# A change to a kernel

A Trainium2 kernel in Tile for eight cores. Each change is traced through the code before it is run; then its result is given, and at the end why.

## The inputs

From the reference program:

~~~python
kernel_name = 'mk_perceiver_d1_seqx_r4_2c4d3d'
~~~

The reference program's inputs, by name, type and shape, before any split over the cores:

~~~text
x: bfloat16 [32, 64, 256]
ctx_1024: bfloat16 [32, 1601, 256]
fside_1x16xSxS2_0: bfloat16 [1, 16, 64, 1601]
L0_xattn_wq: bfloat16 [256, 16, 16]
L0_xattn_bq: bfloat16 [16, 16]
L0_xattn_wk: bfloat16 [256, 16, 16]
L0_xattn_bk: bfloat16 [16, 16]
L0_xattn_wv: bfloat16 [256, 16, 16]
L0_xattn_bv: bfloat16 [16, 16]
L0_xattn_wo: bfloat16 [16, 16, 256]
L0_xattn_bo: bfloat16 [256]
L0_attn_Wq: bfloat16 [256, 2048]
L0_attn_Wk: bfloat16 [256, 256]
L0_attn_Wv: bfloat16 [256, 256]
L0_attn_Wg: bfloat16 [256, 96]
L0_attn_Wo: bfloat16 [2048, 256]
L0_ffn_W_router: bfloat16 [256, 8]
L0_ffn_b_router: bfloat16 [8]
L0_ffn_W1: bfloat16 [8, 256, 1024]
L0_ffn_b1: bfloat16 [8, 1024]
L0_ffn_W2: bfloat16 [8, 1024, 256]
L0_ffn_b2: bfloat16 [8, 256]
~~~

## The kernel

This version passes the check below.

~~~python
import contextlib
import numpy as np
import ml_dtypes
from concourse import bass, mybir
BF = mybir.dt.bfloat16
F32 = mybir.dt.float32
ACT = mybir.ActivationFunctionType
ALU = mybir.AluOpType
AX = mybir.AxisListType
NB = 4
S = 64
D = 256
LK = 1601
NKT = 13
KEYS0 = [k * 128 for k in range(12)] + [LK - 128]
EPS = 1e-5
NRING = 5
FILL = [3900] * 7 + [2500] * 9 + [2200] * 12
def input_shard_spec():
    every = ("core_a", "core_b", "hbm")
    return {"x": (every, None, None), "ctx_1024": (every, None, None)}
def _constants():
    ident = np.eye(128, dtype=np.float32)
    r = np.arange(128)
    qmask = np.stack([((r % 64) // 16 == hh) * 0.25 for hh in range(4)], 1)
    em = np.stack([((r // 16) % 2 == e) * 1.0 for e in range(2)], 1)
    tail = (r >= 128 - (LK - 1536)).astype(np.float32)[:, None]
    key, b = r % 64, r // 64
    q = np.arange(64)
    cm = np.zeros((128, 2, 64), np.float32)
    for bb in range(2):
        cm[:, bb, :] = (b[:, None] == bb) & (q[None, :] >= key[:, None])
    mean = np.stack([(b == bb) / 64.0 for bb in range(2)], 1)
    sel = np.zeros((128, 2, 2, 128), np.float32)
    for bb in range(2):
        for rr in range(2):
            sel[63 + 64 * bb, bb, rr, 64 * rr : 64 * rr + 64] = 1.0
    cols = np.concatenate([qmask, em, tail], 1).astype(np.float32)
    big = np.concatenate(
        [ident, cm.reshape(128, -1), mean, sel.reshape(128, -1)], 1
    ).astype(ml_dtypes.bfloat16)
    return cols, big
def kernel(tc, ins, outs):
    nc = tc.nc
    PE, ACTE, DVE, POOL, SP = nc.tensor, nc.scalar, nc.vector, nc.gpsimd, nc.sync
    out = outs[0]
    x_d = ins["x"].rearrange("b s d -> (b s) d")
    ctx_d = ins["ctx_1024"]
    bias_d = ins["fside_1x16xSxS2_0"].rearrange("o h q k -> (o h q) k")
    cols_np, big_np = _constants()
    cols_d = nc.inline_tensor(cols_np, name="kc_cols")
    big_d = nc.inline_tensor(big_np, name="kc_big")
    with contextlib.ExitStack() as st:
        cp = st.enter_context(tc.sbuf_pool(name="consts", bufs=1))
        wp = st.enter_context(tc.sbuf_pool(name="work", bufs=2))
        lgp = st.enter_context(tc.psum_pool(name="lgp", bufs=4))
        avp = st.enter_context(tc.psum_pool(name="avp", bufs=1))
        pp = st.enter_context(tc.psum_pool(name="pp", bufs=3))
        st.enter_context(tc.manual_schedule(engines={mybir.EngineType.PE, mybir.EngineType.Activation, mybir.EngineType.DVE, mybir.EngineType.Pool}))
        def ppt(shape, dt=F32):
            return pp.tile(shape, dt, name="pp_t", tag="pp")
        def wide(shape, dt=F32):
            return lgp.tile(shape, dt, name="lg", tag="lg")
        def wload(name, ap, shape, eng=SP):
            t = cp.tile(shape, BF, name=name)
            eng.dma_start(out=t[:], in_=ap)
            return t
        def w2d(n):
            a = ins[n]
            return a.rearrange("d h k -> d (h k)") if len(a.shape) == 3 else a
        def tpm(n):
            return w2d(n).rearrange("(t p) m -> p t m", p=128)
        ctxT = {}
        def load_ctx(b):
            t = wp.tile([128, 2, NKT * 128], BF, name="ctxT", tag="ctxT")
            SP.dma_start_transpose(out=t[:, :, 0:1536], in_=ctx_d[b, 0:1536, :])
            SP.dma_start_transpose(out=t[:, :, 1536:1664], in_=ctx_d[b, LK - 128 : LK, :])
            ctxT[b] = t
        big = cp.tile([128, big_np.shape[1]], BF, name="big")
        x_sb = cp.tile([128, 2, D], BF, name="x_sb")
        cols = cp.tile([128, cols_np.shape[1]], F32, name="cols")
        eb = cp.tile([128, NKT, 1024], BF, name="eb", tag="eb")
        SP.dma_start(out=x_sb[:, 0], in_=x_d[0:128, :])
        SP.dma_start(out=big[:, 0:128], in_=big_d[:, 0:128])
        w0 = wp.tile([128, 8, 256], BF, name="w0", tag="aon", bufs=1)
        wk0, wq0 = w0[:, 0:2], w0[:, 2:4]
        ACTE.dma_start(out=wk0, in_=tpm("L0_xattn_wk"))
        ACTE.dma_start(out=wq0, in_=tpm("L0_xattn_wq"))
        wv = wload("wv", tpm("L0_xattn_wv"), [128, 2, 256], ACTE)
        ACTE.dma_start(out=x_sb[:, 1], in_=x_d[128:256, :])
        ctxT[0] = wp.tile([128, 2, NKT * 128], BF, name="ctxT", tag="ctxT")
        SP.dma_start_transpose(out=ctxT[0][:, :, 0:512], in_=ctx_d[0, 0:512, :])
        ident = big[:, 0:128]
        cmask = big[:, 128:256].rearrange("p (b q) -> p b q", b=2)
        meanc = big[:, 256:258]
        selc = big[:, 258:770].rearrange("p (b r m) -> p b r m", b=2, r=2)
        stage = cp.tile([70, 128], BF, name="stage")
        POOL.dma_start(out=stage[0:64, :], in_=ins["L0_ffn_b1"].rearrange("e (c p) -> (e c) p", p=128))
        for i, n in enumerate(("L0_xattn_bk", "L0_xattn_bq")):
            v = ins[n].rearrange("(g c h) k -> c g (h k)", g=2, c=2)
            POOL.dma_start(
                out=stage[64 + 2 * i : 66 + 2 * i, :].rearrange("c (g r) -> c g r", g=2), in_=v
            )
        POOL.dma_start(out=stage[68:70, :], in_=ins["L0_xattn_bv"].rearrange("(a h) k -> a (h k)", a=2))
        POOL.dma_start(out=cols[:], in_=cols_d[:, :])
        def load_bias(k, n):
            k0 = KEYS0[k]
            SP.dma_start_transpose(out=eb[:, k : k + n, :], in_=bias_d[:, k0 : k0 + 128 * n])
        load_bias(0, 2)
        SP.dma_start_transpose(out=ctxT[0][:, :, 512:1536], in_=ctx_d[0, 512:1536, :])
        SP.dma_start_transpose(out=ctxT[0][:, :, 1536:1664], in_=ctx_d[0, LK - 128 : LK, :])
        load_bias(2, 4)
        load_ctx(1)
        SP.dma_start(out=big[:, 128:], in_=big_d[:, 128:])
        load_bias(6, 6)
        load_bias(12, 1)
        wo = wload("wo", ins["L0_xattn_wo"].rearrange("(a h) k f -> (h k) a f", a=2), [128, 2, 256])
        bo = wload("bo", ins["L0_xattn_bo"].rearrange("(o f) -> o f", o=1), [1, 256])
        load_ctx(2)
        aWk = wload("aWk", tpm("L0_attn_Wk"), [128, 2, 256])
        aWv = wload("aWv", tpm("L0_attn_Wv"), [128, 2, 256])
        aWg = wload("aWg", tpm("L0_attn_Wg"), [128, 2, 96])
        aWq = wload("aWq", tpm("L0_attn_Wq"), [128, 2, 2048])
        aWo = wload("aWo", ins["L0_attn_Wo"].rearrange("(m p) f -> p m f", p=128), [128, 16, 256])
        fWr = wload("fWr", tpm("L0_ffn_W_router"), [128, 2, 8])
        fbr = wload("fbr", ins["L0_ffn_b_router"].rearrange("(o f) -> o f", o=1), [1, 8])
        fb2 = wload("fb2", ins["L0_ffn_b2"][:, :], [8, 256])
        load_ctx(3)
        w1_v = ins["L0_ffn_W1"].rearrange("e (t p) f -> e p t f", p=128)
        w2_v = ins["L0_ffn_W2"].rearrange("e (c p) f -> e p c f", p=128)
        Wt = {}
        def load_expert(key, e):
            w1 = wp.tile([128, 2, 1024], BF, name="W1", tag="W1", bufs=NRING)
            w2 = wp.tile([128, 8, 256], BF, name="W2", tag="W2", bufs=NRING)
            SP.dma_start(out=w1[:], in_=w1_v[e])
            SP.dma_start(out=w2[:], in_=w2_v[e])
            Wt[key] = (w1, w2)
        for e in range(NRING):
            load_expert((0, e), e)
        ones = cp.tile([128, 128], BF, name="ones")
        DVE.memset(ones[:], 1.0)
        epsc = cp.tile([128, 2], F32, name="epsc")
        DVE.memset(epsc[:, 0:1], EPS)
        DVE.memset(epsc[:, 1:2], -0.5)
        wk = cp.tile([128, 2, 2, 128], BF, name="wk")
        wq = cp.tile([128, 2, 2, 128], BF, name="wq")
        def permute(dst, src):
            for t in range(2):
                DVE.tensor_copy(
                    dst[:, t].rearrange("p c (g r) -> p c g r", g=2),
                    src[:, t].rearrange("p (g c r) -> p c g r", g=2, c=2))
        bcol = cp.tile([128, 70], F32, name="bcol")
        b1c = lambda e, c: bcol[:, e * 8 + c : e * 8 + c + 1]
        bkc = lambda c: bcol[:, 64 + c : 65 + c]
        bqc = lambda c: bcol[:, 66 + c : 67 + c]
        bvc = lambda c: bcol[:, 68 + c : 69 + c]
        tailm = cols[:, 6:7]
        def layernorm(xt, name):
            stt = wp.tile([128, 6], F32, name=name + "s", tag="ln_s")
            mv = wp.tile([128, 2], F32, name=name + "m", tag="ln_m")
            DVE.bn_stats(stt[:], xt)
            DVE.bn_aggr(mv[:], stt[:])
            ln = wp.tile([128, 2], F32, name=name + "l", tag="ln_l")
            POOL.tensor_tensor(ln[:, 0:1], mv[:, 1:2], epsc[:, 0:1], ALU.add)
            POOL.tensor_tensor(ln[:, 1:2], ln[:, 0:1], epsc[:, 1:2], ALU.pow)
            return mv[:, 0:1], ln[:, 1:2]
        def to_T(xn, name):
            tp = ppt([128, 2, 128], BF)
            for t in range(2):
                PE.transpose(tp[:, t, :], xn[:, 128 * t : 128 * t + 128], ident)
            r = wp.tile([128, 2, 128], BF, name=name, tag="xnT")
            DVE.tensor_copy(r[:], tp[:])
            return r
        def constants():
            stp = ppt([128, 70], BF)
            PE.transpose(stp[:], stage[:], ident[0:70, 0:70])
            DVE.tensor_copy(bcol[:], stp[:])
        Qb = cp.tile([128, 2, 4, 4, 64], BF, name="Qb")
        def normed(h):
            mean, rstd = layernorm(x_sb[:, h, :], "ln1")
            xn = wp.tile([128, D], BF, name="xn1", tag="xn")
            DVE.tensor_scalar(xn[:], x_sb[:, h, :], mean, rstd, ALU.subtract, ALU.mult)
            return xn
        def queries(h, xn):
            xnT = to_T(xn, "xn1T")
            for c in range(2):
                qp = ppt([128, 128])
                for t in range(2):
                    PE.matmul(qp[:], lhsT=wq[:, t, c], rhs=xnT[:, t, :], start=t == 0, stop=t == 1)
                for hh in range(4):
                    DVE.tensor_scalar(
                        Qb[:, c, 2 * h : 2 * h + 2, hh, :],
                        qp[:].rearrange("p (b q) -> p b q", b=2),
                        bqc(c), cols[:, hh : hh + 1], ALU.add, ALU.mult,
                    )
        def exp_bias(k):
            ACTE.activation(eb[:, k, :], eb[:, k, :], ACT.Exp, accum_out=gsum[:, k : k + 1])
        gok = cp.tile([128, 128], F32, name="gok")
        POOL.memset(gok[:], 1.0)
        grec = cp.tile([128, 2, 32], F32, name="grec")
        gsum = cp.tile([128, NKT], F32, name="gsum")
        gcnt = cp.tile([128, NKT], F32, name="gcnt")
        gone = cp.tile([128, 1024], BF, name="gone")
        def bias_floor(k):
            DVE.tensor_scalar(gone[:], eb[:, k, :], 1e-18, None, ALU.is_ge, ALU.add, accum_out=gcnt[:, k : k + 1])
        def in_range(dst, src, lo, hi, tag):
            t = wp.tile(list(src.shape), F32, name="gt_" + tag, tag="gt_" + tag, bufs=1)
            POOL.tensor_scalar(t[:], src, lo, None, ALU.is_ge)
            POOL.tensor_tensor(dst, dst, t[:], ALU.mult)
            POOL.tensor_scalar(t[:], src, hi, None, ALU.is_le)
            POOL.tensor_tensor(dst, dst, t[:], ALU.mult)
        def unsafe_flag():
            gf = cp.tile([128, 64], F32, name="gf")
            POOL.memset(gf[:], 1.0)
            in_range(gf[:], grec[:].rearrange("p h n -> p (h n)"), 1e-18, 1e12, "r")
            in_range(gf[:, 0:NKT], gsum[:], 0.0, 1e18, "s")
            gl = cp.tile([128, 4], F32, name="gl")
            DVE.tensor_reduce(gl[:, 0:1], gcnt[:], AX.X, ALU.min)
            DVE.tensor_scalar(gl[:, 0:1], gl[:, 0:1], 1023.5, None, ALU.is_ge)
            DVE.tensor_reduce(gl[:, 1:2], gf[:], AX.X, ALU.min)
            DVE.tensor_reduce(gl[:, 2:3], gok[:], AX.X, ALU.min)
            DVE.tensor_tensor(gl[:, 1:2], gl[:, 1:2], gl[:, 2:3], ALU.mult)
            gb = cp.tile([128, 1], BF, name="gb")
            DVE.tensor_tensor(gb[:], gl[:, 0:1], gl[:, 1:2], ALU.mult)
            fp = ppt([1, 1])
            PE.matmul(fp[:], lhsT=gb[:], rhs=ones[:, 0:1], start=True, stop=True)
            fl = cp.tile([1, 1], mybir.dt.int32, name="fl")
            DVE.tensor_scalar(fl[:], fp[:], 127.5, None, ALU.is_lt)
            return nc.values_load(fl[0:1, 0:1], min_val=0, max_val=1,
                                  skip_runtime_bounds_check_because="a comparison gives 0 or 1")
        ctxo = cp.tile([128, 2, 2, NB, 64], BF, name="ctxo")
        KTs, Vs, projected = {}, {}, {}
        def project(b):
            cT = ctxT[b]
            KT = wp.tile([128, 2, NKT * 128], BF, name="KT", tag="KT", bufs=3)
            V = wp.tile([128, NKT, 256], BF, name="V", tag="V", bufs=3)
            KTs[b], Vs[b] = KT, V
            projected[b] = 0
            for n0 in range(0, NKT * 128, 512):
                n = min(512, NKT * 128 - n0)
                for c in range(2):
                    kp = ppt([128, 512])
                    for t in range(2):
                        PE.matmul(
                            kp[:, :n], lhsT=wk[:, t, c], rhs=cT[:, t, n0 : n0 + n],
                            start=t == 0, stop=t == 1,
                        )
                    if live["act"]:
                        ACTE.activation(KT[:, c, n0 : n0 + n], kp[:, :n], ACT.Identity, bias=bkc(c))
                    else:
                        DVE.tensor_scalar(KT[:, c, n0 : n0 + n], kp[:, :n], bkc(c), None, ALU.add)
                    yield 2 * n
                for k in range(n0 // 128, (n0 + n) // 128, 2):
                    m = min(2, NKT - k)
                    vp = ppt([128, 2, 256])
                    for j in range(m):
                        for t in range(2):
                            PE.matmul(
                                vp[:, j, :], lhsT=cT[:, t, (k + j) * 128 : (k + j + 1) * 128],
                                rhs=wv[:, t, :], start=t == 0, stop=t == 1,
                            )
                    if live["act"]:
                        ACTE.activation(V[:, k : k + m, :], vp[:, :m, :], ACT.Copy)
                    else:
                        DVE.tensor_copy(V[:, k : k + m, :], vp[:, :m, :])
                    projected[b] = k + m
                    yield 512 * m
        def logits(b, k):
            KT = KTs[b]
            lg = [wide([128, 512]) for _ in range(2)]
            for c in range(2):
                for g in range(2):
                    PE.matmul(
                        lg[g][:, 256 * c : 256 * c + 256],
                        lhsT=KT[64 * g : 64 * g + 64, c, k * 128 : k * 128 + 128],
                        rhs=Qb[64 * g : 64 * g + 64, c, b, :, :],
                        start=True, stop=True,
                    )
            E_t = wp.tile([128, 1024], BF, name="E_t", tag="E", bufs=6)
            for g in range(2):
                ACTE.activation(E_t[:, 512 * g : 512 * g + 512], lg[g][:], ACT.Exp)
            return E_t
        def biased(b, k, E_t):
            eng = POOL if k % 4 == 0 and k < NKT - 1 else DVE
            if k == NKT - 1:
                DVE.scalar_tensor_tensor(E_t[:], E_t[:], tailm, eb[:, k, :], ALU.mult, ALU.mult)
            else:
                eng.tensor_tensor(E_t[:], E_t[:], eb[:, k, :], ALU.mult)
            if (k % 4 == 2 or k == NKT - 1) and floors:
                bias_floor(floors.pop(0))
        avs = {}
        floors = list(range(NKT))
        later = []
        def weighted(b, k, E_t):
            V = Vs[b]
            P_t = E_t[:].rearrange("p (a i n) -> p a i n", a=2, i=4)
            if k == 0:
                avs[b] = avp.tile([128, 2, 2, 2, 64], F32, name="av", tag="av")
            av = avs[b]
            for a in range(2):
                for i in range(4):
                    PE.matmul(
                        av[32 * i : 32 * i + 32, 0, a],
                        lhsT=V[:, k, (4 * a + i) * 32 : (4 * a + i) * 32 + 32],
                        rhs=P_t[:, a, i, :],
                        start=(k == 0 and a == 0), stop=k == NKT - 1, skip_group_check=True,
                    )
            for i in range(4):
                PE.matmul(
                    av[32 * i : 32 * i + 32, 1],
                    lhsT=ones[:, 0:32], rhs=P_t[:, :, i, :],
                    start=False, stop=k == NKT - 1, skip_group_check=True,
                )
            if k < NKT - 1:
                return
            sel = {}
            for j in (1, 0):
                sel[j] = wp.tile([128, 2, 64], F32, name="u", tag=f"u{j}", bufs=1)
                DVE.tensor_scalar(sel[j][:], av[:, j, :, 1, :], cols[:, 5:6], None, ALU.mult)
            for j in (1, 0):
                DVE.scalar_tensor_tensor(sel[j][:], av[:, j, :, 0, :], cols[:, 4:5], sel[j][:],
                                         ALU.mult, ALU.add)
            den, num = sel[1], sel[0]
            in_range(gok[:], den[:].rearrange("p a q -> p (a q)"), 1e-12, 1e18, "d")
            def finish():
                eng = DVE if b == NB - 1 else POOL
                DVE.reciprocal(den[:], den[:])
                yield
                eng.tensor_tensor(num[:], num[:], den[:], ALU.mult)
                for a in range(2):
                    eng.tensor_scalar(num[:, a], num[:, a], bvc(a), None, ALU.add)
                yield
                eng.tensor_copy(ctxo[:, 0, :, b, :], num[:])
                eng.tensor_tensor(ctxo[:, 1, :, b, :], num[:], ctxo[:, 0, :, b, :], ALU.subtract)
            later.append(finish())
        x1 = cp.tile([128, 2, D], F32, name="x1")
        x2 = cp.tile([128, 2, D], F32, name="x2")
        def attn(h, big_psum):
            alloc = wide if big_psum else ppt
            op = ppt([128, 256])
            for a in range(2):
                for j in range(2):
                    PE.matmul(
                        op[:], lhsT=ctxo[:, j, a, 2 * h : 2 * h + 2, :].rearrange("p b q -> p (b q)"),
                        rhs=wo[:, a, :], start=a == 0 and j == 0, stop=False,
                    )
            PE.matmul(op[:], lhsT=ones[0:1, :], rhs=bo[:], start=False, stop=True)
            DVE.tensor_tensor(x1[:, h, :], op[:], x_sb[:, h, :], ALU.add)
            mean, rstd = layernorm(x1[:, h, :], "ln2")
            xn = wp.tile([128, D], BF, name="xn2", tag="xn")
            DVE.tensor_scalar(xn[:], x1[:, h, :], mean, rstd, ALU.subtract, ALU.mult)
            yield 1280
            for _ in range(2):
                yield -1 if h == 0 else 0
            xT = to_T(xn, "xn2T")
            yield 256
            kp = ppt([128, 4, 128])
            for v in range(4):
                for t in range(2):
                    for r in range(2):
                        PE.matmul(kp[64 * r : 64 * r + 64, v, :], lhsT=aWk[:, t, 64 * v : 64 * v + 64],
                                  rhs=xT[:, t, :], start=t == 0, stop=t == 1)
            kT = wp.tile([128, 4, 128], BF, name="akT", tag="akT")
            DVE.tensor_copy(kT[:], kp[:])
            yield 1024
            vp = ppt([128, 512])
            for t in range(2):
                PE.matmul(vp[:, 0:256], lhsT=xT[:, t, :], rhs=aWv[:, t, :], start=t == 0, stop=t == 1)
            for t in range(2):
                PE.matmul(vp[:, 256:352], lhsT=xT[:, t, :], rhs=aWg[:, t, :], start=t == 0, stop=t == 1)
            Vx = wp.tile([128, 4, 65], BF, name="aVx", tag="aVx")
            DVE.memset(Vx[:, :, 64:65], 1.0)
            DVE.tensor_copy(Vx[:, :, 0:64], vp[:, 0:256].rearrange("p (v d) -> p v d", v=4))
            ez = wp.tile([128, 96], F32, name="ez", tag="ez")
            ACTE.activation(ez[:], vp[:, 256:352], ACT.Exp, scale=-1.0)
            DVE.tensor_scalar(ez[:], ez[:], 1.0, None, ALU.add)
            gt = wp.tile([128, 96], F32, name="gt", tag="gt")
            DVE.reciprocal(gt[:], ez[:])
            g3 = gt[:].rearrange("p (h j) -> p h j", j=3)
            gs = wp.tile([128, 32], F32, name="gs", tag="gs")
            DVE.tensor_tensor(gs[:], g3[:, :, 1], g3[:, :, 2], ALU.add)
            gc = wp.tile([128, 16, 2], BF, name="gc", tag="gc")
            DVE.tensor_copy(gc[:].rearrange("p m r -> p (m r)"), g3[:, :, 0])
            yield 700
            qT = wp.tile([128, 16, 128], BF, name="aqT", tag="aqT", bufs=1)
            for m0 in range(0, 16, 4):
                qp = alloc([128, 4, 128])
                for i in range(4):
                    for t in range(2):
                        PE.matmul(qp[:, i, :], lhsT=aWq[:, t, 128 * (m0 + i) : 128 * (m0 + i) + 128],
                                  rhs=xT[:, t, :], start=t == 0, stop=t == 1)
                if m0 // 4 % 2:
                    ACTE.activation(qT[:, m0 : m0 + 4, :], qp[:], ACT.Copy, scale=0.125)
                else:
                    DVE.tensor_scalar(qT[:, m0 : m0 + 4, :], qp[:], 0.125, None, ALU.mult)
                yield 1024
            pT = wp.tile([128, 4, 8, 2, 64], BF, name="apT", tag="apT", bufs=1)
            def scores(sc, c, r):
                for v in (2 * c, 2 * c + 1):
                    for b in range(2):
                        PE.matmul(
                            sc[64 * b : 64 * b + 64, 256 * (v % 2) : 256 * (v % 2) + 256],
                            lhsT=kT[64 * r : 64 * r + 64, v, 64 * b : 64 * b + 64],
                            rhs=qT[64 * r : 64 * r + 64, 4 * v : 4 * v + 4, 64 * b : 64 * b + 64],
                            start=True, stop=True,
                        )
            for c in range(2):
                sc = [alloc([128, 512]) for _ in range(2)]
                for r in range(2):
                    scores(sc[r], c, r)
                for r in range(2):
                    es = wp.tile([128, 8, 64], BF, name="es", tag="es", bufs=2)
                    ACTE.activation(es[:].rearrange("p i q -> p (i q)"), sc[r][:], ACT.Exp)
                    for b in range(2):
                        DVE.tensor_tensor(
                            pT[:, 2 * c + r, :, b, :], es[:],
                            cmask[:, b, :].unsqueeze(1).to_broadcast([128, 8, 64]), ALU.mult)
                yield 1024
            on = wp.tile([128, 32, 64], BF, name="aon", tag="aon", bufs=1)
            for pair in ((0, 7), (14, 21), (28,)):
                banks = []
                for n0 in pair:
                    m = min(7, 32 - n0)
                    ap = alloc([128, 512])
                    for j in range(m):
                        v, i, r = (n0 + j) // 8, (n0 + j) % 8 // 2, (n0 + j) % 2
                        PE.matmul(
                            ap[:, 65 * j : 65 * j + 65],
                            lhsT=pT[:, v // 2 * 2 + r, 4 * (v % 2) + i].rearrange("p b q -> p (b q)"),
                            rhs=Vx[:, v, :], start=True, stop=True)
                    f = wp.tile([128, 7], F32, name="af", tag="af")
                    banks.append((n0, m, ap[:, 0 : 65 * m].rearrange("p (j d) -> p j d", d=65), f))
                for n0, m, av_, f in banks:
                    DVE.reciprocal(grec[:, h, n0 : n0 + m], av_[:, :, 64])
                for n0, m, av_, f in banks:
                    DVE.tensor_tensor(f[:, :m], grec[:, h, n0 : n0 + m], gs[:, n0 : n0 + m], ALU.mult)
                for n0, m, av_, f in banks:
                    DVE.tensor_tensor(
                        on[:, n0 : n0 + m, :], av_[:, :, 0:64],
                        f[:, :m].unsqueeze(2).to_broadcast([128, m, 64]), ALU.mult)
                yield 920
            cp_ = ppt([128, 64])
            vmp = cp_[:, 0:8].rearrange("p (v b) -> p v b", v=4)
            for v in range(4):
                for r in range(2):
                    PE.matmul(vmp[64 * r : 64 * r + 64, v, :], lhsT=Vx[:, v, 0:64], rhs=meanc,
                              start=True, stop=True)
            gcp = cp_[:, 16:48].rearrange("p (b m) -> p b m", b=2)
            for b in range(2):
                for r in range(2):
                    PE.matmul(gcp[:, b], lhsT=selc[:, b, r, :], rhs=gc[:, :, r],
                              start=r == 0, stop=r == 1)
            vm = wp.tile([128, 4, 2], F32, name="vm", tag="vm")
            DVE.tensor_copy(vm[:], vmp)
            cv = wp.tile([128, 16, 2], F32, name="cv", tag="cv")
            for b in range(2):
                DVE.tensor_tensor(cv[:, :, b].rearrange("p (v i) -> p v i", v=4),
                                  gcp[:, b].rearrange("p (v i) -> p v i", v=4),
                                  vm[:, :, b : b + 1].to_broadcast([128, 4, 4]), ALU.mult)
            yield 600
            oT = wp.tile([128, 16, 128], BF, name="aoT", tag="aqT", bufs=1)
            for n0 in (0, 8):
                tp = alloc([128, 8, 128], BF)
                for j in range(8):
                    n = 2 * (n0 + j)
                    PE.transpose(tp[:, j, :], on[:, n : n + 2, :].rearrange("p a d -> p (a d)"), ident)
                if n0:
                    ACTE.activation(oT[:, n0 : n0 + 8, :], tp[:, 0:8], ACT.Copy)
                else:
                    DVE.tensor_copy(oT[:, n0 : n0 + 8, :], tp[:, 0:8])
                oe = oT[:, n0 : n0 + 8, :].rearrange("p n (b q) -> p n b q", b=2)[:, :, :, 63]
                DVE.tensor_tensor(oe, oe, cv[:, n0 : n0 + 8, :], ALU.add)
                yield 1024
            op = ppt([128, 256])
            for n0 in (0, 8):
                for n in range(n0, n0 + 8):
                    PE.matmul(op[:], lhsT=oT[:, n, :], rhs=aWo[:, n, :],
                              start=n == 0, stop=n == 15)
                yield 2048
            DVE.tensor_tensor(x2[:, h, :], op[:], x1[:, h, :], ALU.add)
        fin = cp.tile([128, 2, D], BF, name="fin")
        def ffn(h, big_psum, experts):
            alloc = wide if big_psum else ppt
            mean, rstd = layernorm(x2[:, h, :], "ln3")
            xn = wp.tile([128, D], F32, name="xn3", tag="xn3", bufs=1)
            DVE.tensor_scalar(xn[:], x2[:, h, :], mean, rstd, ALU.subtract, ALU.mult)
            xh = wp.tile([128, D], BF, name="xn3h", tag="xn")
            DVE.tensor_copy(xh[:], xn[:])
            xl = wp.tile([128, D], BF, name="xn3l", tag="xnl", bufs=1)
            DVE.tensor_tensor(xl[:], xn[:], xh[:], ALU.subtract)
            for _ in range(4 if h == 0 else 1):
                yield -1
            xT = to_T(xh, "xn3T")
            xTl = to_T(xl, "xn3Tl")
            yield 512
            rp = ppt([128, 8])
            for j, xx in enumerate((xT, xTl)):
                for t in range(2):
                    PE.matmul(rp[:], lhsT=xx[:, t, :], rhs=fWr[:, t, :], start=t == 0 and j == 0, stop=False)
            PE.matmul(rp[:], lhsT=ones[0:1, :], rhs=fbr[:], start=False, stop=True)
            lgt = wp.tile([128, 8], F32, name="lgt", tag="lgt")
            DVE.tensor_copy(lgt[:], rp[:])
            top = wp.tile([128, 8], F32, name="top", tag="top")
            DVE.max(top[:], lgt[:])
            dl = wp.tile([128, 8], F32, name="dl", tag="dl")
            DVE.tensor_scalar(dl[:], lgt[:], top[:, 0:1], None, ALU.subtract)
            ex = wp.tile([128, 8], F32, name="ex", tag="ex")
            ACTE.activation(ex[:], dl[:], ACT.Exp)
            wm = wp.tile([128, 8], F32, name="wm", tag="wm")
            ws = wp.tile([128, 1], F32, name="ws", tag="ws")
            DVE.scalar_tensor_tensor(wm[:], lgt[:], top[:, 1:2], ex[:], ALU.is_ge, ALU.mult,
                                     accum_out=ws[:])
            wr = wp.tile([128, 1], F32, name="wr", tag="wr")
            DVE.reciprocal(wr[:], ws[:])
            DVE.tensor_scalar(wm[:], wm[:], wr[:], None, ALU.mult)
            wb = wp.tile([128, 8], BF, name="wb", tag="wb")
            DVE.tensor_copy(wb[:], wm[:])
            state = {"acc": x2[:, h, :]}
            def accumulate(yp, scal, last):
                if last:
                    dst = fin[:, h, :]
                else:
                    dst = x2[:, h, :]
                if scal is None:
                    DVE.tensor_tensor(dst, yp[:], state["acc"], ALU.add)
                else:
                    DVE.scalar_tensor_tensor(dst, yp[:], scal, state["acc"], ALU.mult, ALU.add)
                state["acc"] = dst
            def second(e, hT, last):
                w2 = Wt[(h, e)][1]
                yp = ppt([128, 256])
                for c in range(8):
                    PE.matmul(yp[:], lhsT=hT[:, c, :], rhs=w2[:, c, :], start=c == 0, stop=c == 7)
                accumulate(yp, wm[:, e : e + 1], last)
            prev = None
            for n, e in enumerate(experts):
                w1 = Wt[(h, e)][0]
                hT = wp.tile([128, 8, 128], BF, name="hT", tag="hT")
                for c0 in (0, 4):
                    hp = alloc([128, 4, 128])
                    for c in range(4):
                        for t in range(2):
                            PE.matmul(
                                hp[:, c, :], lhsT=w1[:, t, (c0 + c) * 128 : (c0 + c + 1) * 128],
                                rhs=xT[:, t, :], start=t == 0, stop=t == 1)
                    for c in range(4):
                        if live["relu"] > (c0 == 0):
                            ACTE.activation(hT[:, c0 + c, :], hp[:, c, :], ACT.Relu, bias=b1c(e, c0 + c))
                        else:
                            DVE.tensor_scalar(hT[:, c0 + c, :], hp[:, c, :], b1c(e, c0 + c), 0.0,
                                              ALU.add, ALU.max)
                    yield 1024
                if n == 1:
                    wtp = ppt([8, 128], BF)
                    PE.transpose(wtp[:], wb[:], ident)
                    wT = wp.tile([8, 128], BF, name="wT", tag="wT")
                    DVE.tensor_copy(wT[:], wtp[:])
                if n == 2:
                    b2p = ppt([128, 256])
                    PE.matmul(b2p[:], lhsT=wT[:], rhs=fb2[:], start=True, stop=True)
                    accumulate(b2p, None, False)
                if prev is not None:
                    second(*prev, False)
                    yield 2048
                prev = (e, hT)
                nxt = NEXT_LOAD.get((h, n))
                if nxt is not None:
                    load_expert(*nxt)
            second(*prev, True)
            yield 2048
        def drain(g):
            for _ in g:
                pass
        def pull(g, cols_):
            got = 0
            while g is not None and got < cols_:
                n = next(g, None)
                if n is None:
                    return False
                got += n
            return True
        def constants():
            stp = ppt([128, 70], BF)
            PE.transpose(stp[:], stage[:], ident[0:70, 0:70])
            DVE.tensor_copy(bcol[:], stp[:])
        NEXT_LOAD = {}
        for n in range(8):
            nx = n + NRING - 1
            if n >= 1 and nx < 8:
                NEXT_LOAD[(0, n)] = ((0, nx), nx)
        order1 = [(i + 8 - NRING) % 8 for i in range(8)]
        def chain(*gs):
            for g in gs:
                yield from g()
        bulk = chain(lambda: project(0), lambda: project(1), lambda: project(2), lambda: project(3))
        bulk2 = ffn(0, False, list(range(8)))
        primary = None
        live = {"act": False, "relu": 1, "credit": 0, "bulk": True, "primary": False, "bulk2": False}
        def fill(cols_, chunks=1):
            got = -live["credit"]
            while got < cols_:
                n = None
                if chunks and live["primary"]:
                    n = next(primary, None)
                    chunks -= 1
                    if n is None:
                        live["primary"] = False
                        live["bulk2"] = True
                        continue
                elif live["bulk"]:
                    n = next(bulk, None)
                    if n is None:
                        live["bulk"] = False
                        continue
                elif live["bulk2"]:
                    n = next(bulk2, None)
                    if n is None:
                        live["bulk2"] = False
                        continue
                else:
                    live["credit"] = 0
                    return
                if n < 0:
                    live["credit"] = 0
                    return
                got += n
            live["credit"] = cols_ - got
        steps = []
        for b in range(NB):
            for k0 in range(0, NKT, 2):
                steps.append((b, list(range(k0, min(NKT, k0 + 2)))))
        permute(wk, wk0)
        xn = normed(0)
        constants()
        for k in range(2):
            exp_bias(k)
        permute(wq, wq0)
        for _ in range(2):
            next(bulk)
        queries(0, xn)
        xn = normed(1)
        pend = [[], []]
        for s_, (b, ks) in enumerate(steps):
            while projected.get(b, 0) <= ks[-1]:
                next(bulk)
            if s_ == 2:
                queries(1, xn)
            Es = [(b, k, logits(b, k)) for k in ks]
            if b == 0:
                for k in ks:
                    if k + 2 < NKT:
                        exp_bias(k + 2)
            for p in pend[1]:
                weighted(*p)
            if s_ == 16:
                primary = attn(0, False)
                live["primary"] = True
            share = FILL[s_] // 3
            for i in range(3):
                if i < len(pend[0]):
                    biased(*pend[0][i])
                live["act"] = i == 2 and b > 0
                live["relu"] = i > 0
                fill(share)
                for g in later:
                    next(g, None)
            live["act"] = False
            live["relu"] = 1
            pend = [Es, pend[0]]
        for p in pend[1]:
            weighted(*p)
        fill(1000)
        for p in pend[0]:
            biased(*p)
        fill(1000)
        for p in pend[0]:
            weighted(*p)
        for g in later:
            drain(g)
        while live["primary"]:
            fill(1)
        fill(4500)
        for e in range(8):
            Wt[(1, e)] = Wt.get((0, e))
        primary = attn(1, True)
        live["primary"] = True
        live["relu"] = 2
        while live["primary"]:
            fill(1800)
        for n in range(8 - NRING):
            NEXT_LOAD[(1, n + 1)] = ((1, n), n)
        last = ffn(1, True, order1)
        next(last)
        while live["bulk2"]:
            fill(2000)
        live["relu"] = 1
        for e in range(8):
            Wt[(1, e)] = Wt[(0, e)]
        next(last)
        next(last)
        next(last)
        flag = unsafe_flag()
        drain(last)
        with tc.If(flag != 0, preferred_fallthrough_block=False):
            zp = ppt([128, 128])
            PE.matmul(zp[:], lhsT=ident, rhs=ident, start=True, stop=True)
            DVE.tensor_copy(fin[:, 0, 0:128], zp[:])
            ACTE.activation(fin[:, 0, 128:256], zp[:], ACT.Copy)
            POOL.tensor_copy(fin[:, 1, 128:256], ident)
            SP.dma_start(out=fin[:, 1, 0:128], in_=big_d[:, 0:128])
        every = cp.tile([128, 8, 2 * D], BF, name="every", tag="eb")
        with tc.collective(replica_groups=[list(range(8))], shared_outs=[every[:]], sems=1) as cc:
            (recv,) = cc.sems
            inc = cc.remote_dma_broadcast_einops(
                every[:], fin[:].rearrange("p h d -> p (h d)"), remote_sem=recv, repeat="R p f -> S p R f")
            cc.wait_inc(recv, inc, acquire=[every[:]])
        out_v = out.rearrange("b s d -> (b s) d").rearrange("(r h p) d -> p r h d", r=8, h=2)
        for h in range(2):
            SP.dma_start(out=out_v[:, :, h, :], in_=every[:].rearrange("p r (h d) -> p r h d", h=2)[:, :, h, :])
~~~

## The check

Each version is built for the chip and then run in the instruction-level simulator with its race detector on. The run must end, and the outputs must be finite and agree with the reference within bounds. A version can fail by a data race, a semaphore race, a deadlock, NaN or inf, wrong values, a read of memory that it has not written, or a refusal by the build. The simulator fills memory that was never written with NaN and refuses most reads of bytes that still belong to an earlier tile. Tile gives a tile its slot at its first write; tiles of one tag take their slots in the order in which the code first writes them, while other ready work may be reordered; a deadlock over slots is found when the kernel is built. The race detector takes semaphore waits and drains, with what follows from them, as order. Queue order serves between TensorE's matmuls and transposes, except in the row-tile case below; on another engine it does not order a compute instruction's write after an earlier compute instruction's read, whatever the distance. It also counts as data races, when nothing orders them, two engines on one PSUM bank and 32-partition quadrant, reads included; two matmuls from different row tiles of one tiling mode into one bank and quadrant; and two Pool instructions in which different Q7 cores both read or both write the same 16 partitions, the cores being counted from each operand's start partition. A wait on an engine's compute instruction covers its earlier compute instructions. Most reads of SBUF or PSUM bytes last written under another tensor's name are refused, padding included.

## Change 1, to the kernel above

~~~diff
--- before.py
+++ after.py
@@ -222,11 +222,12 @@
             DVE.tensor_tensor(gl[:, 1:2], gl[:, 1:2], gl[:, 2:3], ALU.mult)
             gb = cp.tile([128, 1], BF, name="gb")
             DVE.tensor_tensor(gb[:], gl[:, 0:1], gl[:, 1:2], ALU.mult)
+            yield
             fp = ppt([1, 1])
             PE.matmul(fp[:], lhsT=gb[:], rhs=ones[:, 0:1], start=True, stop=True)
             fl = cp.tile([1, 1], mybir.dt.int32, name="fl")
             DVE.tensor_scalar(fl[:], fp[:], 127.5, None, ALU.is_lt)
-            return nc.values_load(fl[0:1, 0:1], min_val=0, max_val=1,
+            live["flag"] = nc.values_load(fl[0:1, 0:1], min_val=0, max_val=1,
                                   skip_runtime_bounds_check_because="a comparison gives 0 or 1")
         ctxo = cp.tile([128, 2, 2, NB, 64], BF, name="ctxo")
         KTs, Vs, projected = {}, {}, {}
@@ -286,7 +287,7 @@
                 DVE.scalar_tensor_tensor(E_t[:], E_t[:], tailm, eb[:, k, :], ALU.mult, ALU.mult)
             else:
                 eng.tensor_tensor(E_t[:], E_t[:], eb[:, k, :], ALU.mult)
-            if (k % 4 == 2 or k == NKT - 1) and floors:
+            if b >= 2 and k % 2 == 0 and floors:
                 bias_floor(floors.pop(0))
         avs = {}
         floors = list(range(NKT))
@@ -321,20 +322,55 @@
                 DVE.scalar_tensor_tensor(sel[j][:], av[:, j, :, 0, :], cols[:, 4:5], sel[j][:],
                                          ALU.mult, ALU.add)
             den, num = sel[1], sel[0]
-            in_range(gok[:], den[:].rearrange("p a q -> p (a q)"), 1e-12, 1e18, "d")
             def finish():
                 eng = DVE if b == NB - 1 else POOL
-                DVE.reciprocal(den[:], den[:])
+                rec = wp.tile([128, 2, 64], F32, name="rec", tag="rec", bufs=1)
+                DVE.reciprocal(rec[:], den[:])
                 yield
-                eng.tensor_tensor(num[:], num[:], den[:], ALU.mult)
+                eng.tensor_tensor(num[:], num[:], rec[:], ALU.mult)
                 for a in range(2):
                     eng.tensor_scalar(num[:, a], num[:, a], bvc(a), None, ALU.add)
                 yield
                 eng.tensor_copy(ctxo[:, 0, :, b, :], num[:])
                 eng.tensor_tensor(ctxo[:, 1, :, b, :], num[:], ctxo[:, 0, :, b, :], ALU.subtract)
+                yield
+                if not live["safe"]:
+                    in_range(gok[:], den[:].rearrange("p a q -> p (a q)"), 1e-12, 1e18, "d")
             later.append(finish())
         x1 = cp.tile([128, 2, D], F32, name="x1")
         x2 = cp.tile([128, 2, D], F32, name="x2")
+        def safe_scores(pT, qT, kT):
+            mp = ppt([128, 128], BF)
+            PE.transpose(mp[:], big[:, 128:256], ident)
+            am = wp.tile([128, 64], F32, name="am", tag="am", bufs=1)
+            for b in range(2):
+                r_ = slice(64 * b, 64 * b + 64)
+                DVE.tensor_scalar(am[r_, :], mp[r_, r_], 1.0, 1e30, ALU.subtract, ALU.mult)
+            for r in range(2):
+                for c in range(2):
+                    sn = ppt([128, 8, 64])
+                    for j in range(8):
+                        v, i = 2 * c + j // 4, j % 4
+                        for b in range(2):
+                            PE.matmul(
+                                sn[64 * b : 64 * b + 64, j, :],
+                                lhsT=qT[64 * r : 64 * r + 64, 4 * v + i, 64 * b : 64 * b + 64],
+                                rhs=kT[64 * r : 64 * r + 64, v, 64 * b : 64 * b + 64],
+                                start=True, stop=True)
+                    ss = wp.tile([128, 8, 64], F32, name="ss", tag="E")
+                    DVE.tensor_tensor(ss[:], sn[:], am[:].unsqueeze(1).to_broadcast([128, 8, 64]), ALU.add)
+                    mx = wp.tile([128, 8], F32, name="mx", tag="mx")
+                    DVE.tensor_reduce(mx[:], ss[:], AX.X, ALU.max)
+                    DVE.tensor_tensor(ss[:], ss[:], mx[:].unsqueeze(2).to_broadcast([128, 8, 64]), ALU.subtract)
+                    pb = wp.tile([128, 8, 2, 64], BF, name="pb", tag="E")
+                    DVE.memset(pb[:], 0.0)
+                    for b in range(2):
+                        r_ = slice(64 * b, 64 * b + 64)
+                        ACTE.activation(pb[r_, :, b, :], ss[r_, :, :], ACT.Exp)
+                    tp = ppt([128, 8, 128], BF)
+                    for j in range(8):
+                        PE.transpose(tp[:, j, :], pb[:, j].rearrange("p b k -> p (b k)"), ident)
+                    DVE.tensor_copy(pT[:, 2 * c + r].rearrange("p j b q -> p j (b q)"), tp[:])
         def attn(h, big_psum):
             alloc = wide if big_psum else ppt
             op = ppt([128, 256])
@@ -404,18 +440,21 @@
                             rhs=qT[64 * r : 64 * r + 64, 4 * v : 4 * v + 4, 64 * b : 64 * b + 64],
                             start=True, stop=True,
                         )
-            for c in range(2):
-                sc = [alloc([128, 512]) for _ in range(2)]
-                for r in range(2):
-                    scores(sc[r], c, r)
-                for r in range(2):
-                    es = wp.tile([128, 8, 64], BF, name="es", tag="es", bufs=2)
-                    ACTE.activation(es[:].rearrange("p i q -> p (i q)"), sc[r][:], ACT.Exp)
-                    for b in range(2):
-                        DVE.tensor_tensor(
-                            pT[:, 2 * c + r, :, b, :], es[:],
-                            cmask[:, b, :].unsqueeze(1).to_broadcast([128, 8, 64]), ALU.mult)
-                yield 1024
+            if live["safe"]:
+                safe_scores(pT, qT, kT)
+            else:
+                for c in range(2):
+                    sc = [alloc([128, 512]) for _ in range(2)]
+                    for r in range(2):
+                        scores(sc[r], c, r)
+                    for r in range(2):
+                        es = wp.tile([128, 8, 64], BF, name="es", tag="es", bufs=2)
+                        ACTE.activation(es[:].rearrange("p i q -> p (i q)"), sc[r][:], ACT.Exp)
+                        for b in range(2):
+                            DVE.tensor_tensor(
+                                pT[:, 2 * c + r, :, b, :], es[:],
+                                cmask[:, b, :].unsqueeze(1).to_broadcast([128, 8, 64]), ALU.mult)
+                    yield 1024
             on = wp.tile([128, 32, 64], BF, name="aon", tag="aon", bufs=1)
             for pair in ((0, 7), (14, 21), (28,)):
                 banks = []
@@ -589,13 +628,87 @@
             if n >= 1 and nx < 8:
                 NEXT_LOAD[(0, n)] = ((0, nx), nx)
         order1 = [(i + 8 - NRING) % 8 for i in range(8)]
+        def true_max_path():
+            live.update(safe=True, act=False, relu=1, primary=False, bulk=False, bulk2=False)
+            biasN = cp.tile([128, 8, NKT * 128], BF, name="biasN", tag="eb")
+            bias_n = bias_d.rearrange("(r p) k -> p r k", p=128)
+            SP.dma_start(out=biasN[:, :, 0:1536], in_=bias_n[:, :, 0:1536])
+            SP.dma_start(out=biasN[:, :, 1536:], in_=bias_n[:, :, LK - 128 : LK])
+            for b in range(NB):
+                ctxN = wp.tile([128, NKT, 256], BF, name="ctxN", tag="V", bufs=3)
+                SP.dma_start(out=ctxN[:, 0:12, :], in_=ctx_d[b, 0:1536, :].rearrange("(k p) d -> p k d", p=128))
+                SP.dma_start(out=ctxN[:, 12, :], in_=ctx_d[b, LK - 128 : LK, :])
+                cT = wp.tile([128, 2, NKT * 128], BF, name="ctxT", tag="ctxT")
+                ctxT[b] = cT
+                for k in range(NKT):
+                    tp = ppt([128, 2, 128], BF)
+                    for t in range(2):
+                        PE.transpose(tp[:, t, :], ctxN[:, k, 128 * t : 128 * t + 128], ident)
+                    DVE.tensor_copy(cT[:, :, 128 * k : 128 * k + 128], tp[:])
+                drain(project(b))
+                KT = KTs[b]
+                mxs = wp.tile([128, 8, 4], F32, name="mxs", tag="mxs", bufs=1)
+                for pr in range(8):
+                    g, c, j = pr // 4, pr // 2 % 2, pr % 2
+                    for i, n0 in enumerate(range(0, NKT * 128, 512)):
+                        n = min(512, NKT * 128 - n0)
+                        mp = ppt([128, 512])
+                        PE.matmul(mp[:, :n],
+                                  lhsT=Qb[64 * g : 64 * g + 64, c, b, 2 * j : 2 * j + 2, :].rearrange("p h q -> p (h q)"),
+                                  rhs=KT[64 * g : 64 * g + 64, c, n0 : n0 + n], start=True, stop=False)
+                        PE.matmul(mp[:, :n], lhsT=ident, rhs=biasN[:, pr, n0 : n0 + n], start=False, stop=True)
+                        DVE.tensor_reduce(mxs[:, pr, i : i + 1], mp[:, :n], AX.X, ALU.max)
+                mx = wp.tile([128, 8], F32, name="mxr", tag="mxr", bufs=1)
+                DVE.tensor_reduce(mx[:], mxs[:], AX.X, ALU.max)
+                nm = wp.tile([128, 2, 8], BF, name="nm", tag="nm", bufs=1)
+                DVE.tensor_scalar(nm[:, 0, :], mx[:], -1.0, None, ALU.mult)
+                DVE.tensor_tensor(mx[:], mx[:], nm[:, 0, :], ALU.add)
+                DVE.tensor_scalar(nm[:, 1, :], mx[:], -1.0, None, ALU.mult)
+                nmb = wp.tile([8, 2, 8, 128], BF, name="nmb", tag="aon", bufs=1)
+                for j in range(2):
+                    tp = ppt([8, 128], BF)
+                    PE.transpose(tp[:], nm[:, j, :], ident)
+                    nmT = wp.tile([8, 128], BF, name="nmT", tag="nmT", bufs=1)
+                    DVE.tensor_copy(nmT[:], tp[:])
+                    DVE.tensor_tensor(nmb[:, j], nmT[:].unsqueeze(1).to_broadcast([8, 8, 128]),
+                                      ident[0:8, 0:8].unsqueeze(2).to_broadcast([8, 8, 128]), ALU.mult)
+                for k in range(NKT):
+                    E_t = wp.tile([128, 1024], BF, name="E_t", tag="E", bufs=6)
+                    for g in range(2):
+                        lg = wide([128, 512])
+                        for j in range(2):
+                            PE.matmul(lg[:], lhsT=ones[0:8, :],
+                                      rhs=nmb[:, j, 4 * g : 4 * g + 4, :].rearrange("p r n -> p (r n)"),
+                                      start=j == 0, stop=False)
+                        for pr in range(4):
+                            PE.matmul(lg[:, 128 * pr : 128 * pr + 128],
+                                      lhsT=biasN[:, 4 * g + pr, 128 * k : 128 * k + 128], rhs=ident,
+                                      start=False, stop=False)
+                        for c in range(2):
+                            PE.matmul(lg[:, 256 * c : 256 * c + 256],
+                                      lhsT=KT[64 * g : 64 * g + 64, c, 128 * k : 128 * k + 128],
+                                      rhs=Qb[64 * g : 64 * g + 64, c, b, :, :], start=False, stop=c == 1)
+                        ACTE.activation(E_t[:, 512 * g : 512 * g + 512], lg[:], ACT.Exp)
+                    if k == NKT - 1:
+                        DVE.tensor_scalar(E_t[:], E_t[:], tailm, None, ALU.mult)
+                    weighted(b, k, E_t)
+                drain(later[-1])
+            NEXT_LOAD.clear()
+            for h in range(2):
+                drain(attn(h, True))
+                for e in range(NRING):
+                    load_expert((h, e), e)
+                for n in range(1, 9 - NRING):
+                    NEXT_LOAD[(h, n)] = ((h, n + NRING - 1), n + NRING - 1)
+                g = ffn(h, True, list(range(8)))
+                drain(g)
         def chain(*gs):
             for g in gs:
                 yield from g()
         bulk = chain(lambda: project(0), lambda: project(1), lambda: project(2), lambda: project(3))
         bulk2 = ffn(0, False, list(range(8)))
         primary = None
-        live = {"act": False, "relu": 1, "credit": 0, "bulk": True, "primary": False, "bulk2": False}
+        live = {"safe": False, "act": False, "relu": 1, "credit": 0, "bulk": True, "primary": False, "bulk2": False}
         def fill(cols_, chunks=1):
             got = -live["credit"]
             while got < cols_:
@@ -696,18 +809,16 @@
         live["relu"] = 1
         for e in range(8):
             Wt[(1, e)] = Wt[(0, e)]
-        next(last)
-        next(last)
-        next(last)
-        flag = unsafe_flag()
+        guard = unsafe_flag()
+        for _ in range(3):
+            next(last)
+        next(guard)
+        for _ in range(6):
+            next(last)
+        drain(guard)
         drain(last)
-        with tc.If(flag != 0, preferred_fallthrough_block=False):
-            zp = ppt([128, 128])
-            PE.matmul(zp[:], lhsT=ident, rhs=ident, start=True, stop=True)
-            DVE.tensor_copy(fin[:, 0, 0:128], zp[:])
-            ACTE.activation(fin[:, 0, 128:256], zp[:], ACT.Copy)
-            POOL.tensor_copy(fin[:, 1, 128:256], ident)
-            SP.dma_start(out=fin[:, 1, 0:128], in_=big_d[:, 0:128])
+        with tc.If(live["flag"] != 0, preferred_fallthrough_block=False):
+            true_max_path()
         every = cp.tile([128, 8, 2 * D], BF, name="every", tag="eb")
         with tc.collective(replica_groups=[list(range(8))], shared_outs=[every[:]], sems=1) as cc:
             (recv,) = cc.sems
~~~

### Trace

Step 1. Inventory of the hunks.
- `unsafe_flag` becomes a generator with one `yield` before `fp`, and stores `live["flag"]`.
- `biased`: the `bias_floor` condition becomes `b >= 2 and k % 2 == 0`.
- `finish`: new tile `rec` (512 B, bufs=1); `in_range(gok, den)` moves to a fourth stage under `not live["safe"]`.
- `safe_scores`: tags `am`, `mx`, `ss`/`pb` on tag "E", PSUM from `pp`.
- `attn` branches on `live["safe"]`.
- `true_max_path`: `biasN` on tag "eb", `ctxN` on "V", `cT` on "ctxT", `nmb` on "aon", new `mxs`, `mxr`, `nm`, `nmT`; it reruns attention and ffn.
- The tail interleaves `guard` with `last`, and the If body calls `true_max_path()`.

Step 2. Is every column of `gcnt` written before `DVE.tensor_reduce(gl[:, 0:1], gcnt[:], ...)`? At b=2 the even k are 0,2,...,12, seven pops giving columns 0..6. At b=3 seven more chances pop 7..12, then `floors` is empty. All 13 are written. `eb` holds exponentials from b=0 on and nothing rewrites it before the If. Closed.

Step 3. Does `finish` still deliver `ctxo` before `attn(0)` reads it? b=1 has steps 7..13; its k=12 passes `weighted` at step 15 through `pend[1]`. The three `next(g, None)` calls of step 15 run reciprocal, num, ctxo. `attn(0)` is created at step 16, and the range test runs at that step's first `next`. For b=3, `for g in later: drain(g)` runs all four stages. `den` is now preserved by `rec`, so the delayed test reads the true denominator. The next write of tag `u1` is a whole batch later, and Tile makes it wait for the Pool reader. Closed by the `drain` and by the third `next`.

Step 4. Does the guard read anything unwritten, or run out of yields? `last` has given one -1. Three `next` calls reach 512, 1024, 1024; `next(guard)` then computes `gb` from `gcnt`, `grec` (both h complete, since `while live["primary"]` ended), `gsum` and `gok`. Six more `next` calls stay inside the eight-expert loop. `drain(guard)` issues `fp`, `fl` and the load, so `live["flag"]` exists before `tc.If(live["flag"] != 0`. `fp` is a fresh pp tile; no ffn pp tile is left waiting for a later-coded reader across a yield. `fl` depends on DVE and PE work already issued, so no cycle arises.

Step 5. Space. Tags padded to 32 B. consts: 68,640 B (`eb` 26,624, `aWq` and `aWo` 8,192 each, `Qb` 4,096, the rest small). work: `aon` 4,096, `ctxT` 13,312, W1+W2 40,960, KT+V 39,936, E 12,288, `apT` 8,192, `aqT` 4,096, `hT` 4,096, the remainder 14,144, giving 141,120. Before: 209,760. New: 512+256+64+128+32+32+256 = 1,280, total 211,040. The Trainium skill's SBUF page gives about 208 KiB usable. About 1,800 B remain. `biasN` is 8·1664·2 = 26,624, equal to `eb`; `nmb` 4,096 equals `on`; `ss` and `pb` are 2,048 each, equal to `E_t`. It fits.

Step 6. Tag "E" is requested with `bufs=6` by `E_t` and without `bufs` by `ss` and `pb`, where the pool default is 2. How the builder treats that difference is not printed. With either count the order ss, pb, ss, pb is satisfiable, because each `ss` ends with the ACT exponential and each `pb` with the transposes, all before the next pair. This remains an unseen point.

Step 7. `safe_scores` by hand. `big[:, 128:256]` transposed has partition (b q), column (b key); `mp[r_, r_]` gives 1 or 0, hence 0 or -1e30 in `am`. `sn` is 8·64·4 = 2,048 B, one bank. Inside one `sn`, r is fixed, so only one row tile writes that bank; the two b values are column tiles. A bank moves to the other r only after DVE read it. `pb` is zeroed, then only the block of the same b is filled; after transposition `pT[:, 2c+r]` has partition (b key), free j,(b q), with j = 4·(v%2)+i, as the `ap` matmul indexes it. Closed.

Step 8. `true_max_path` indexing. Head = 8g+4c+hh and pair pr = 4g+2c+j, so `biasN[:, pr]` holds heads 2pr, 2pr+1, matching `Qb[..., 2*j : 2*j+2, :]`. Columns 1536: hold keys LK-128 on, as `cT` does for k=12. `mxs` has four chunks, 0, 512, 1024, 1536, all written. `nmb` is diagonal over r, and the `ones[0:8, :]` matmul sums it to the negative max of each column. `lg` opens once with `start=j == 0` over 512 columns, and later matmuls accumulate. Row extents are 8, 128 and 64 partitions, so no two row tiles of one tiling mode meet in that bank. The final `stop=c == 1` covers only half of the columns; the group belongs to one bank, and the PSUM page says the last flag has no observable effect.

Step 9. Slots in the If. "V": ctxN0, V0, ctxN1, V1... over three slots, each freed by the next batch. W1/W2: five loads, then `NEXT_LOAD[(h,1)]` loads expert 5 after `second` of expert 0; likewise 6 and 7. For h=1 all five slots are free after `drain(g)`. "eb": `eb`, `biasN`, `every`, first written in that order; the last `biasN` reader is in the b=3 loop. No deadlock follows.

Step 10. Engine rules. Pool touches only SBUF (`num`, `rec`, `gok`). DVE pairs in new code start in the same quadrant, such as `nmT`/`ident` at 0 and `ss`/`mx` at 0; the slices at 64 have one PSUM input. `accum_out` stays F32. DMAs in the branch carry no cast: `bias_d` and `ctx_d` already feed BF tiles through SP transposes. Legal.

Step 11. Weighing. No certain fault was found. The residual risks are the unequal `bufs` on tag "E" and the narrow space margin, both builder matters. The riskiest new access is `biasN` over `eb`, then `every`; it is closed by the code order of tag "eb" together with Tile's wait for the earlier tile's readers, the last reader of `eb` being `biased` at b=3, k=12. The forecast is a pass.

Verdict before the run: it passes the check (chance of passing: 75 in 100).

### Result

The version was refused by the build.

~~~text
AssertionError: In a pool, same tags must have the same bufs, align_bytes and offset, but bufs 2 != 6 or align_bytes 32 != 32 or offset None != None for
~~~

## Trying a fix

Step 6 names this fault: in the message's "bufs 2 != 6", 6 belongs to `E_t` and 2 is the pool default taken by `ss` and `pb`, all tagged "E". The message is cut after "for". Both late requests need `bufs=6`, since `E_t` needs its six slots.

~~~diff
--- before.py
+++ after.py
@@ -358,10 +358,10 @@
                                 rhs=kT[64 * r : 64 * r + 64, v, 64 * b : 64 * b + 64],
                                 start=True, stop=True)
-                    ss = wp.tile([128, 8, 64], F32, name="ss", tag="E")
+                    ss = wp.tile([128, 8, 64], F32, name="ss", tag="E", bufs=6)
                     DVE.tensor_tensor(ss[:], sn[:], am[:].unsqueeze(1).to_broadcast([128, 8, 64]), ALU.add)
                     mx = wp.tile([128, 8], F32, name="mx", tag="mx")
                     DVE.tensor_reduce(mx[:], ss[:], AX.X, ALU.max)
                     DVE.tensor_tensor(ss[:], ss[:], mx[:].unsqueeze(2).to_broadcast([128, 8, 64]), ALU.subtract)
-                    pb = wp.tile([128, 8, 2, 64], BF, name="pb", tag="E")
+                    pb = wp.tile([128, 8, 2, 64], BF, name="pb", tag="E", bufs=6)
                     DVE.memset(pb[:], 0.0)
                     for b in range(2):
~~~

All three requests for tag "E" now state 6, and the other shared tags ("V", "ctxT", "aon", "eb") already agree in both places. Each tile of the tag is 2,048 bytes, so the total stays at 211,040 of about 212,992 bytes. What may still show is a fault that the build had not reached: the narrow space, or the `lg` group in `true_max_path`, whose last flag covers only half of the bank. Chance of passing: 73 in 100.

The patched version passed the check.

The pass confirms that equal counts let the build proceed and that the space sufficed; it does not show that the branch behind the flag ran, and nothing ran on a chip. The patch cures the fault, adds no order and gives up nothing. "All three requests for tag "E"" is false: there are four, with `E_t` in `logits` and again in `true_max_path`. "agree in both places" is also false: "aon", "eb" and "ctxT" have three or more requests each.

## Why change 1 failed

One tag in one pool is one set of slots, so every request for it must declare the same slot count, with an omitted `bufs` read as the pool's default. The rule is the one that the build's message states. Before the change the tag "E" had one request, in `logits`, so nothing could disagree with it. The body of the If is traced whatever the flag's value at run time, so a disagreement inside it is met at build time.

On a chip. The build refuses this version, so no program exists and nothing reaches a chip.

The trace in hindsight. Step 6 found the right place, but it asked only whether either count could be scheduled, called the builder's treatment an unseen point, and step 11 forecast a pass. Agreement of the declarations was the question.

The printed code gives a strong hint. The tiles on tag "aon" all carry `bufs=1`, including the new `nmb`; `qT` and `oT` on "aqT" both carry `bufs=1`; the new `ctxN` on "V" repeats `bufs=3`; the new `E_t` repeats `bufs=6`. Only `ss` and `pb` leave out a count that the other tiles of their tag state.

Step 5 also counted "E" as 12,288 bytes, six slots of 2,048, so it already assumed one count for the tag. The patched version makes that assumption true.

To carry over. When a change places a new tile on an existing pool tag, compare its `bufs`, the pool's default included, with every other tile of that tag; the message asks the same of `align_bytes` and `offset`. A mismatch is refused by the build even if either count could be scheduled.
